# Order of dense matmul steps and score matmuls inside the attention head-pair loop

A Trainium2 kernel in raw Bass for eight cores, reviewed for correctness before it was run.

## The reference

~~~python
import numpy as np
import jax
import jax.numpy as jnp
def _softmax(x, axis=-1):
    return jax.nn.softmax(x, axis=axis)
def _gelu(x):
    return jax.nn.gelu(x, approximate=True)
def _silu(x):
    return jax.nn.silu(x)
def _sigmoid(x):
    return jax.nn.sigmoid(x)
def _layernorm(x, axis=-1, eps=1e-5):
    m = jnp.mean(x, axis=axis, keepdims=True)
    v = jnp.var(x, axis=axis, keepdims=True)
    return (x - m) / jnp.sqrt(v + eps)
def _scatter_add(tgt, idx, src, axis=0):
    return tgt.at[idx].add(src)
def _segment_sum(src, seg, n):
    return jax.ops.segment_sum(src, seg, n)
kernel_name = 'mk_sandwich_d1_jaxref_1024_27425e'
def setup_inputs(seed: int = 0):
    np.random.seed(seed)
    _w = jnp.asarray
    def _L0_attn_setup():
        import jax, jax.numpy as jnp
        import numpy as np
        NUM_HEADS = 16
        WINDOW = 256
        def _sliding_window_attn(x, wq, wk, wv, wo):
            B, S, D = x.shape
            H, W = (NUM_HEADS, WINDOW)
            Dh = D // H
            nb = S // W
            def proj(w):
                y = (x @ w.T).reshape(B, nb, W, H, Dh)
                return y.transpose(0, 3, 1, 2, 4)
            q = proj(wq)
            k = proj(wk)
            v = proj(wv)
            zpad = jnp.zeros((B, H, 1, W, Dh), dtype=x.dtype)
            kpad = jnp.concatenate([zpad, k], axis=2)
            vpad = jnp.concatenate([zpad, v], axis=2)
            k2 = jnp.concatenate([kpad[:, :, :-1], kpad[:, :, 1:]], axis=3)
            v2 = jnp.concatenate([vpad[:, :, :-1], vpad[:, :, 1:]], axis=3)
            scores = jnp.einsum('bhjqd,bhjkd->bhjqk', q, k2) / jnp.sqrt(jnp.asarray(Dh, dtype=x.dtype))
            qi = jnp.arange(W)[:, None]
            ki = jnp.arange(2 * W)[None, :]
            band = (ki >= qi + 1) & (ki <= qi + W)
            kpos_ok = (jnp.arange(nb)[:, None, None] - 1) * W + ki[None] >= 0
            mask = band[None] & kpos_ok
            neg = jnp.finfo(scores.dtype).min
            scores = jnp.where(mask[None, None], scores, neg)
            attn = jax.nn.softmax(scores, axis=-1)
            out = jnp.einsum('bhjqk,bhjkd->bhjqd', attn, v2)
            out = out.transpose(0, 2, 3, 1, 4).reshape(B, S, D)
            return out @ wo.T
        key = jax.random.key(seed)
        k1, k2, k3, k4, k5 = jax.random.split(key, 5)
        B, S, D = (2, 4096, 1024)
        scale = 0.02
        return {'x': jax.random.normal(k1, (B, S, D), dtype=jnp.float32), 'wq': jax.random.normal(k2, (D, D), dtype=jnp.float32) * scale, 'wk': jax.random.normal(k3, (D, D), dtype=jnp.float32) * scale, 'wv': jax.random.normal(k4, (D, D), dtype=jnp.float32) * scale, 'wo': jax.random.normal(k5, (D, D), dtype=jnp.float32) * scale}
    _L0_attn_in = _L0_attn_setup()
    def _L0_ffn_setup():
        import jax, jax.numpy as jnp
        import numpy as np
        INPUT_SIZE = 1024
        OUTPUT_SIZE = 1024
        key = jax.random.key(seed)
        kx, kt, kp, ktn, kpn = jax.random.split(key, 5)
        x = jax.random.normal(kx, (8, 2048, INPUT_SIZE), dtype=jnp.float32)
        theta = jax.random.normal(kt, (INPUT_SIZE, OUTPUT_SIZE), dtype=jnp.float32) * 0.02
        phi = jax.random.normal(kp, (INPUT_SIZE, OUTPUT_SIZE), dtype=jnp.float32) * 0.02
        theta_noise = jax.random.normal(ktn, (INPUT_SIZE, OUTPUT_SIZE), dtype=jnp.float32) * 0.01
        phi_noise = jax.random.normal(kpn, (INPUT_SIZE, OUTPUT_SIZE), dtype=jnp.float32) * 0.01
        return {'x': x, 'theta': theta, 'phi': phi, 'theta_noise': theta_noise, 'phi_noise': phi_noise}
    _L0_ffn_in = _L0_ffn_setup()
    _d = {
        "L0_attn_x": _L0_attn_in["x"],
        "L0_attn_wq": _L0_attn_in["wq"],
        "L0_attn_wk": _L0_attn_in["wk"],
        "L0_attn_wv": _L0_attn_in["wv"],
        "L0_attn_wo": _L0_attn_in["wo"],
        "L0_ffn_theta": _L0_ffn_in["theta"],
        "L0_ffn_phi": _L0_ffn_in["phi"],
        "L0_ffn_theta_noise": _L0_ffn_in["theta_noise"],
        "L0_ffn_phi_noise": _L0_ffn_in["phi_noise"],
    }
    _x0 = _d["L0_attn_x"]
    _d["L0_attn_x"] = jax.random.normal(jax.random.fold_in(jax.random.key(seed), 1), (16, 2048, 1024), dtype=_x0.dtype)
    del _x0
    return _d
def reference(L0_attn_x, L0_attn_wq, L0_attn_wk, L0_attn_wv, L0_attn_wo, L0_ffn_theta, L0_ffn_phi, L0_ffn_theta_noise, L0_ffn_phi_noise):
    def _L0_attn_ref(x, wq, wk, wv, wo):
        import jax, jax.numpy as jnp
        import numpy as np
        NUM_HEADS = 16
        WINDOW = 256
        def _sliding_window_attn(x, wq, wk, wv, wo):
            B, S, D = x.shape
            H, W = (NUM_HEADS, WINDOW)
            Dh = D // H
            nb = S // W
            def proj(w):
                y = (x @ w.T).reshape(B, nb, W, H, Dh)
                return y.transpose(0, 3, 1, 2, 4)
            q = proj(wq)
            k = proj(wk)
            v = proj(wv)
            zpad = jnp.zeros((B, H, 1, W, Dh), dtype=x.dtype)
            kpad = jnp.concatenate([zpad, k], axis=2)
            vpad = jnp.concatenate([zpad, v], axis=2)
            k2 = jnp.concatenate([kpad[:, :, :-1], kpad[:, :, 1:]], axis=3)
            v2 = jnp.concatenate([vpad[:, :, :-1], vpad[:, :, 1:]], axis=3)
            scores = jnp.einsum('bhjqd,bhjkd->bhjqk', q, k2) / jnp.sqrt(jnp.asarray(Dh, dtype=x.dtype))
            qi = jnp.arange(W)[:, None]
            ki = jnp.arange(2 * W)[None, :]
            band = (ki >= qi + 1) & (ki <= qi + W)
            kpos_ok = (jnp.arange(nb)[:, None, None] - 1) * W + ki[None] >= 0
            mask = band[None] & kpos_ok
            neg = jnp.finfo(scores.dtype).min
            scores = jnp.where(mask[None, None], scores, neg)
            attn = jax.nn.softmax(scores, axis=-1)
            out = jnp.einsum('bhjqk,bhjkd->bhjqd', attn, v2)
            out = out.transpose(0, 2, 3, 1, 4).reshape(B, S, D)
            return out @ wo.T
        return _sliding_window_attn(x, wq, wk, wv, wo)
    def _L0_ffn_ref(x, theta, phi, theta_noise, phi_noise):
        import jax, jax.numpy as jnp
        import numpy as np
        INPUT_SIZE = 1024
        OUTPUT_SIZE = 1024
        real = jnp.einsum('bti,io->bto', x, jnp.cos(theta + theta_noise))
        imag = jnp.einsum('bti,io->bto', x, jnp.sin(phi + phi_noise))
        return jnp.sqrt(real * real + imag * imag)
    x = L0_attn_x
    x = x + _layernorm(_L0_attn_ref(_layernorm(x, axis=-1), L0_attn_wq, L0_attn_wk, L0_attn_wv, L0_attn_wo), axis=-1)
    x = x + _layernorm(_L0_ffn_ref(_layernorm(x, axis=-1), L0_ffn_theta, L0_ffn_phi, L0_ffn_theta_noise, L0_ffn_phi_noise), axis=-1)
    return x
~~~

## The kernel before

This version passed the check below.

Parts that the change does not touch are left out, as marked.

~~~python
import contextlib
import numpy as np
import ml_dtypes
import concourse.bass as bass
import concourse.mybir as mybir
from concourse.bass_utils import run_bass_kernel_spmd
F32 = mybir.dt.float32
BF16 = mybir.dt.bfloat16
AF = mybir.ActivationFunctionType
ALU = mybir.AluOpType
AX = mybir.AxisListType
D = 1024
DH = 64
W = 256
KC = 8
HP = 8
EPS = 1e-5
NEG = -1.0e30
HALF_PI_REST = float(np.float64(np.pi / 2) - np.float64(np.float32(np.pi / 2)))
class Ctr:
    def __init__(self, sem):
        self.sem = sem
# ... lines 23 to 58 left out
def build_nc(seqs=2, nblk=8):
    NB = seqs * nblk
    T = NB * W
    nc = bass.Bass("TRN2", target_bir_lowering=False, dynamic_dma_scratch_size=1024)
    x_d = nc.dram_tensor("x", [T, D], F32, kind="ExternalInput").ap()
    y_d = nc.dram_tensor("y", [T, D], F32, kind="ExternalOutput").ap()
    w_d = [nc.dram_tensor(n, [D, D], F32, kind="ExternalInput").ap()
           for n in ["wkT", "wqT", "wvT", "woT"]]
    tr_d = [[nc.dram_tensor(n, [D, D], F32, kind="ExternalInput").ap() for n in p]
            for p in [["tha", "thb"], ["pha", "phb"]]]
    mask_d = nc.dram_tensor("mask", [128, 256], F32, kind="ExternalInput").ap()
    eye_d = nc.dram_tensor("eye", [128, 128], F32, kind="ExternalInput").ap()
    cst_d = nc.dram_tensor("cst", [128, 8], F32, kind="ExternalInput").ap()
    x2_d = nc.dram_tensor("x2", [T, D], F32).ap()
    trig_d = nc.dram_tensor("trig", [2, 2, 128, KC * D], BF16).ap()
    sums_d = nc.dram_tensor("sums", [2, 2, 128, 8192], BF16).ap()
    with contextlib.ExitStack() as ctx:
        E = ctx.enter_context
        wreg = [E(nc.sbuf_tensor(f"wreg{i}", [128, 16384], BF16)) for i in range(4)]
        x_sb = E(nc.sbuf_tensor("x_sb", [128, 2048], F32))
        xth = E(nc.sbuf_tensor("xth", [128, 2048], BF16))
        xtl = E(nc.sbuf_tensor("xtl", [128, 2048], BF16))
        q_sb = E(nc.sbuf_tensor("q_sb", [128, 2048], F32))
        k_sb = E(nc.sbuf_tensor("k_sb", [128, 4096], F32))
        v_sb = E(nc.sbuf_tensor("v_sb", [128, 4096], F32))
        p_sb = E(nc.sbuf_tensor("p_sb", [128, 1536], F32))
        pt_sb = E(nc.sbuf_tensor("pt_sb", [128, 1536], F32))
        aoh = E(nc.sbuf_tensor("aoh", [128, 2048], BF16))
        aol = E(nc.sbuf_tensor("aol", [128, 2048], BF16))
        o_sb = E(nc.sbuf_tensor("o_sb", [128, 1024], F32))
        r_sb = E(nc.sbuf_tensor("r_sb", [128, 2048], F32))
        xnh = E(nc.sbuf_tensor("xnh", [128, 2048], BF16))
        mask = E(nc.sbuf_tensor("mask_s", [128, 256], F32))
        eye = E(nc.sbuf_tensor("eye_s", [128, 128], F32))
        cst = E(nc.sbuf_tensor("cst_s", [128, 8], F32))
        stats = E(nc.sbuf_tensor("stats", [128, 224], F32))
        bank = [E(nc.psum_tensor(f"pb{i}", [128, 512], F32)) for i in range(8)]
        DB, SB, TB, AB = (0, 1), (2, 3, 4), (5, 6), 7
        def new(name):
            return Ctr(E(nc.semaphore(name)))
# ... lines 99 to 160 left out
        LN_X, LN_O, LN_M = 24, 64, (104, 144)
# ... lines 162 to 708 left out
                            c_xw[n], dst[:, c:c + w].rearrange("p (k t) -> p k t", t=128), src[:, c:c + w])
                tok["a_rows"] = tok["aw", 1]
                st["a_in"] = [tok["aw", 0], tok["aw", 1]]
            def turn_s(q):
                c = slice(q * 1024, (q + 1) * 1024)
                sp.wait(st["h", ("s", q)], st["l", ("s", q)])
                for dst, src in ((dsh, obf), (dsl, slo)):
                    tok["sw", q] = sp.turn(
                        c_xw[2 + q], dst[:, c].rearrange("p (k t) -> p k t", t=128), src[:, c])
            def ends():
                tok["s_rows"] = (tok["sw", 0], tok["sw", 1])
                for p in range(3):
                    tok["wx", b % 2, "a", p] = tok["aw", p // 2]
                for p in range(4):
                    tok["wx", b % 2, "s", p] = tok["sw", p // 2]
                if b + 1 < NB:
                    load_x(x2_d, b + 1, st["a_in"])
            return [lambda: stat(0), lambda: stat(1), rstd, lambda: app(0),
                    lambda: (app(1), high_a()), lambda: (sums12(), high_a2()),
                    lambda: (sums34(), high_s(0)), lambda: (low_a(), high_s(1)),
                    lambda: (low_a2(), turn_a()), lambda: (low_s(0), turn_s(0)),
                    lambda: (low_s(1), turn_s(1), ends())]
        def wino(b):
            par = b % 2
            bk, st = {}, {}
            def product(r, name, xp, wp):
                first = (r, name) not in bk
                if first:
                    bk[r, name] = dense_bank()
                    pe.wait(*bfree[bk[r, name]])
                bank_ = bank[bk[r, name]]
                kind, p = xp
                xh, xl = qrt[par][kind == "s"]
                pe.wait(tok["wx", par, kind, p], tok["wt", r])
                if wp[0] == "t":
                    pe.wait(tok["ws", r])
                t = None
                for kc in range(4):
                    c = p * 512 + kc * 128
                    if wp[0] == "t":
                        o = wp[1] * 2048 + kc * 512
                        ws_h, ws_l = (v[:, o:o + 512] for v in sums[r])
                    else:
                        ws_h, ws_l = (f(r, kc + 4 * wp[1], wp[2] * 512, 512) for f in (wh, wl))
                    for i, (a, w) in enumerate(three(xh[:, c:c + 128], xl[:, c:c + 128], ws_h, ws_l)):
                        f = lambda e, a=a, w=w, s=(first and kc == 0 and i == 0), z=(kc == 3 and i == 2): \
                            e.matmul(bank_[:], a, w, start=s, stop=z, skip_group_check=not first)
                        if kc == 3 and i == 2:
                            t = pe.inc(f)
                        else:
                            pe.do(f)
                return t
            def keep(r, name, n, t):
                ac.wait(t, tok.get(("hold", n)))
                src, dst = bank[bk[r, name]], hold[n]
                te = ac.inc(lambda e: e.activation(dst, src[:], AF.Copy))
                st["keep", n] = te
                return te
            def part(r, tt, nh):
                o = tt * 1024 + nh * 512
                return (sq, mg)[r][:, o:o + 512]
            def square(r, tt, nh, src, t):
                dst = part(r, tt, nh)
                ac.wait(t, tok.get(("mg", tt, nh)))
                te = ac.inc(lambda e: e.activation(dst, src, AF.Square))
                if r == 1:
                    later.extend(ln_m(b, tt, nh, nh != tt, dst, part(0, tt, nh), te))
                return te
            def total(r, name, n, tt, nh, t):
                dst, src = part(r, tt, nh), bank[bk[r, name]]
                dv.wait(t, st["keep", n], tok.get(("mg", tt, nh)))
                te = dv.inc(lambda e: e.tensor_tensor(dst, src[:], hold[n], ALU.add))
                tok["hold", n] = te
                square(r, tt, nh, dst, te)
                return te
            def p1(r):
                t = product(r, "a", ("a", 0), ("b", 0, 0))
                st["p1", r] = keep(r, "a", r, t)
            def p2(r):
                t = product(r, "c", ("a", 1), ("b", 1, 0))
                bfree[bk[r, "c"]] = (total(r, "c", r, 0, 0, t),)
            def p6(r):
                pe.wait(st["p1", r])
                t = product(r, "a", ("s", 1), ("t", T2))
                st["u2", r] = keep(r, "a", 2 + r, t)
            def p7(r):
                t = product(r, "b", ("s", 2), ("t", T3))
                st["p7", r] = keep(r, "b", r, t)
            def p5(r):
                pe.wait(st["u2", r])
                t = product(r, "a", ("s", 0), ("t", T1))
                st["c22", r] = total(r, "a", r, 1, 1, t)
            def p4(r):
                pe.wait(st["p7", r])
                t = product(r, "b", ("a", 2), ("t", T4))
                bfree[bk[r, "b"]] = (total(r, "b", 2 + r, 1, 0, t),)
            def p3(r):
                pe.wait(st["c22", r])
                t = product(r, "a", ("s", 3), ("b", 1, 1))
                bfree[bk[r, "a"]] = (square(r, 0, 1, bank[bk[r, "a"]][:], t),)
                tok["wino", par] = t
            return [lambda f=f, r=r: f(r) for f in (p1, p2, p6, p7, p5, p4, p3) for r in range(2)]
        def next_rows(b):
            if b + 1 < NB:
                xt_rows((b + 1) % 2, [tok.get(("f_pe", (b + 1) % 2)), tok["s", NB - 1, 7]])
                if b + 2 < NB:
                    load_x(x2_d, b + 2, [tok["xt_done"], tok["x2"]])
                load_resid2(b + 1)
        def run(steps, n):
            for _ in range(min(n, len(steps))):
                steps.pop(0)()
        f32o, f32w = wreg[3][:].bitcast(F32), wreg[2][:].bitcast(F32)
        st_a = [(f32o[:, i * 2048:(i + 1) * 2048], c_w[i]) for i in range(4)]
        st_b = [(f32w[:, i * 2048:(i + 1) * 2048], c_wb[i]) for i in range(4)]
        for c in range(4):
            weight_load(0, c, *st_a[c])
        for c in range(4):
            weight_load(1, c, *st_b[c])
        weight_hi(0, 0, st_a[0][0])
        for f in ln_x(False):
            f()
        weight_lo(0, 0, st_a[0][0])
        for f in range(4):
            xt_fill(f, ())
        load_x(x_d, 1, [tok["xt_pe"]])
        for c in range(4):
            if c > 0:
                weight_pair(0, c, st_a[c][0])
            weight_load(2, c, *st_a[c], tok["wc", 0, c])
        for c in range(4):
            weight_pair(1, c, st_b[c][0])
        first_kq(0)
        if NB > 1:
            for f in ln_x(False):
                f()
        st_o = [(r_sb[:], c_w[4]), (v_sb[:, 2048:4096], c_w[5])]
        for c in range(2):
            weight_load(3, c, *st_o[c])
        for c in range(4):
            weight_pair(2, c, st_a[c][0], tok["w", 1])
        first_kq(1)
        steps = v_steps(0, 0)
        run(steps, 2)
        scores(0, 0, 0)
        scores(0, 0, 1)
        run(steps, 2)
        later = []
        def wo_pair(c):
            weight_pair(3, c, st_o[c % 2][0], [x for i in range(4) for x in tok["wc", 2, i]])
            tok["wo_hi"], tok["wo_stage"] = tok["w", 3]
        later += [lambda: wo_pair(0), lambda: wo_pair(1)]
        later += [lambda c=c: weight_load(3, c, *st_o[c % 2], tok["wc", 3, c - 2]) for c in (2, 3)]
        later += [lambda: None, lambda: wo_pair(2), lambda: wo_pair(3)]
        pend, done = [], 5
        for g in range(NB):
            last = g == NB - 1
            for s in range(HP):
                dense = []
                if s == 0:
                    dense = v_steps(g, 1)
                    if g > 0:
                        dense += o_steps(g - 1, 0, 0) + o_steps(g - 1, 0, 1)
                    if not last:
                        nextkq = [f for m in range(8) for w in range(2) for f in kq_steps(g + 1, m, w)]
                    else:
                        pend = ffn(0)
                elif s == 1 and g > 0:
                    dense = o_steps(g - 1, 1, 0) + o_steps(g - 1, 1, 1)
                elif s < 7 and not last:
                    n = (5 if s < 5 else 6) if g == 0 else (7 if s in (2, 6) else 6)
                    dense, nextkq = nextkq[:n], nextkq[n:]
                elif last:
                    n = -(-len(pend) // (8 - s))
                    dense, pend = pend[:n], pend[n:]
                else:
                    dense = v_steps(g + 1, 0)
                def fill(f):
                    if s == 0 and g == 0 and NB > 1:
                        xt_fill(f, [tok.get(("v_pe", f))])
                def nxt(qs):
                    if s < 7:
                        scores(g, s + 1, qs)
                    elif not last:
                        scores(g + 1, 0, qs)
                def go(n):
                    if later:
                        later.pop(0)()
                    run(dense, n)
                per = {4: [1, 1, 1, 1, 0], 5: [1, 1, 1, 1, 1], 6: [1, 1, 1, 1, 2],
                       7: [1, 2, 1, 1, 2]}.get(len(dense), [2, 2, 2, 2, 2])
                if len(dense) == 4 and s in (2, 3, 4, 5, 6):
                    per = [1, 1, 1, 0, 1]
                transposes(g, s, 0)
                go(per[0])
                fill(0)
                nxt(0)
                go(per[1])
                transposes(g, s, 1)
                go(per[2])
                fill(1)
                nxt(1)
                go(per[3])
                fill(2)
                fill(3)
                if s == 0 and g > 0:
                    xt_rows(0, [tok["v", g, 1], tok["v_pe", 3]])
                evict = attend(g, s)
                if s > 1:
                    evict()
                go(per[4])
                if s == 1:
                    evict()
                if s == 0:
                    gone = [tok["xt_done"] if g > 0 else tok["xt_pe"]]
                    if g + 2 < NB:
                        load_x(x_d, g + 2, gone)
                    elif g + 2 == NB:
                        load_x(x2_d, 0, [*gone, tok["x2"]])
                    elif NB > 1:
                        load_x(x2_d, 1, [*gone, tok["x2"]])
                if s == 2 and g > 0:
                    chunks = range((g - 1) * 16 // (NB - 2), min(g * 16 // (NB - 2), 16))
                    for i in chunks:
                        later += trig_chunk(i)
                    done = 5 if len(chunks) < 2 else 6
                if s == done:
                    while later:
                        later.pop(0)()
                    load_res(g)
                if s == (2 if last else done) and NB > 1:
                    later += ln_x()
                if s == 7 and g == NB - 2:
                    load_trig([tok["trig_st"], tok["kq", 0, g + 1, 7], tok["kq", 1, g + 1, 7]])
                if s == 1 and last:
                    sp.wait(tok["v", g, 1])
                    load_resid2(0)
                if s == 6 and last:
                    while later:
                        later.pop(0)()
                    next_rows(0)
        load_sums(1, [tok["av_last"]])
        steps = ffn(1)
        run(steps, 3)
        for n, f in enumerate(o_steps(NB - 1, 0, 0) + o_steps(NB - 1, 0, 1)
                              + o_steps(NB - 1, 1, 0) + o_steps(NB - 1, 1, 1)):
            f()
            if later:
                later.pop(0)()
        load_sums(0, [tok["o_pe", NB - 1]])
        while later:
            run(steps, 1)
            later.pop(0)()
        turn["banks"] = DB + SB[:2]
        tok["wino", 0] = tok["wino", 1] = tok["o_pe", NB - 1]
        tok["s_rows"], tok["a_rows"] = (tok["x2"], tok["o_free"]), tok["xt_done"]
        rows = rows_parts(2)
        run(steps, len(steps) - 17)
        while steps:
            run(steps, 1)
            run(rows, 1)
            if later:
                later.pop(0)()
        turn["banks"] = tuple(range(8))
        for b in range(2, NB):
            load_resid2(b)
            rows = rows_parts(b + 1) if b + 1 < NB else []
            for n, f in enumerate(wino(b)):
                f()
                if later:
                    later.pop(0)()
                if n > 0:
                    run(rows, 1)
        while later:
            later.pop(0)()
        sp.wait(tok["y", 0], tok.get(("y", 1)))
        block = E(nc.Block())
        @block.sync
        def _(e):
            sp.emit(e)
        @block.tensor
        def _(e):
            pe.emit(e)
        @block.vector
        def _(e):
            dv.emit(e)
        @block.scalar
        def _(e):
            ac.emit(e)
        @block.gpsimd
        def _(e):
            po.emit(e)
    return nc
def _host_consts():
    qi = np.arange(128)[:, None]
    ki = np.arange(128)[None, :]
    mask = np.zeros((128, 256), dtype=np.float32)
    mask[:, 0:128] = np.where(ki >= qi + 1, 0.0, NEG)
    mask[:, 128:256] = np.where(ki <= qi, 0.0, NEG)
    eye = np.eye(128, dtype=np.float32)
    cst = np.zeros((128, 8), dtype=np.float32)
    cst[:, 0] = np.pi / 2
    cst[:, 2:4] = -0.5
    return mask, eye, cst
def make_in_map(x_shard, wq, wk, wv, wo, tha, thb, pha, phb):
    mask, eye, cst = _host_consts()
    return {
        "x": np.ascontiguousarray(x_shard.reshape(-1, D)),
        "wqT": np.ascontiguousarray(wq.T),
        "wkT": np.ascontiguousarray(wk.T),
        "wvT": np.ascontiguousarray(wv.T),
        "woT": np.ascontiguousarray(wo.T),
        "tha": np.ascontiguousarray(tha),
        "thb": np.ascontiguousarray(thb),
        "pha": np.ascontiguousarray(pha),
        "phb": np.ascontiguousarray(phb),
        "mask": mask, "eye": eye, "cst": cst,
    }
def kernel(L0_attn_x, L0_attn_wq, L0_attn_wk, L0_attn_wv, L0_attn_wo,
           L0_ffn_theta, L0_ffn_phi, L0_ffn_theta_noise, L0_ffn_phi_noise):
    x = np.asarray(L0_attn_x, dtype=np.float32)
    wq = np.asarray(L0_attn_wq, dtype=np.float32)
    wk = np.asarray(L0_attn_wk, dtype=np.float32)
    wv = np.asarray(L0_attn_wv, dtype=np.float32)
    wo = np.asarray(L0_attn_wo, dtype=np.float32)
    tha = np.asarray(L0_ffn_theta, dtype=np.float32)
    thb = np.asarray(L0_ffn_theta_noise, dtype=np.float32)
    pha = np.asarray(L0_ffn_phi, dtype=np.float32)
    phb = np.asarray(L0_ffn_phi_noise, dtype=np.float32)
    n_cores, seqs, nblk = 8, 2, 8
    nc = build_nc(seqs=seqs, nblk=nblk)
    in_maps = [make_in_map(x[c * seqs:(c + 1) * seqs], wq, wk, wv, wo,
                           tha, thb, pha, phb)
               for c in range(n_cores)]
    res = run_bass_kernel_spmd(nc, in_maps, core_ids=list(range(n_cores)))
    y = np.concatenate(
        [np.asarray(r["y"]).reshape(seqs, nblk * W, D) for r in res.results], axis=0)
    return y
~~~

## The change

The main loop interleaves attention for one head pair with chunks of projection or FFN work, so that TensorE stays busy while softmax runs on the other engines. This version issues the fourth dense chunk, `go(per[3])`, directly after `go(per[2])` and `fill(1)`. The second half of the next pair's scores, `nxt(1)`, then follows it. The aim is a longer dense run after the transposes and more time for the score banks and the softmax to drain.

~~~diff
--- before.py
+++ after.py
@@ -905,10 +905,10 @@
                 go(per[1])
                 transposes(g, s, 1)
                 go(per[2])
                 fill(1)
+                go(per[3])
                 nxt(1)
-                go(per[3])
                 fill(2)
                 fill(3)
                 if s == 0 and g > 0:
                     xt_rows(0, [tok["v", g, 1], tok["v_pe", 3]])
~~~

## The check

The check is the build for the chip, then a run in the instruction-level simulator with its race detector on. The run must end, and the outputs must be finite and agree with the reference within bounds. The ways it can end:

A. it passes
B. a data race: two accesses to the same memory (SBUF, PSUM or DRAM) that nothing orders, a PSUM bank conflict among them
C. a semaphore race: a wait that different increments can meet, or an increment or clear that is not ordered with a wait and can change what the wait sees
D. deadlock or hang: instructions wait on each other for ever, whether the build finds the cycle, the simulator stops, or the run times out
E. NaN or inf turns up in an output or on the way
F. wrong values: finite, but they differ from the reference by more than the check allows
G. a read of memory that was never written or still holds another tile's data, or an access out of bounds
H. the build refuses the kernel: no space, an operand or instruction that the hardware rules do not allow, or a check of the builder such as low-precision accumulation
I. the chip stops the program with an error

## The review, before the run

The kernel is raw Bass with hand-made tokens. A token exists only once its producer has been emitted, so moving a step across `scores` can change which reads its waits cover. The edit swaps the dense steps of `go(per[3])` (plus at most one `later` item) with `scores(g, s + 1, 1)` or `scores(g + 1, 0, 1)`.

**Buffers shared by the swapped parts.** `q_sb` is 2048 wide, which is 8 pairs × 256 tokens, so it has one slot. `k_sb` is 4096 wide, so it has two slots by block parity. Block g+1's K therefore lands where block g-1's K lies, and scores of block g still read that slot through the sliding window. For qs=1, queries 128..255 need keys 129..511 of the 512-key window. That includes prior-block columns 128..255 of the same pair. A projection step for (g+1, m) may overwrite K or Q of pair m only after `scores(g, m, 1)`.

**Counting `nextkq`.** It lists m in 0..7, w in 0..1. The slices are 7+6+6+6+7 = 32 for g>0 and 5·4+6·2 = 32 for g=0. That gives two steps per (m, w) and four per m. For each s, the step now ahead of `nxt(1)`, with g>0:
- s=2: steps 0..6, per `[1, 2, 1, 1, 2]`. The moved step is 4 (m=1), against scores of pair 3. Safe.
- s=3: steps 7..12. The moved step is 10 (m=2), against pair 4. Safe.
- s=4: steps 13..18. The moved step is 16 (m=4), against pair 5. Safe.
- s=5: steps 19..24. The moved step is 22 (m=5), against pair 6. Safe.
- s=6: steps 25..31. go0 takes 25, go1 takes 26 and 27, go2 takes 28, and go3 takes 29. Step 29 is m=7, w=0, second step, against `scores(g, 7, 1)`. Same pair.

For g=0, s=6 holds steps 26..31 with `[1, 1, 1, 1, 2]`, and again go3 is step 29.

Step 29 finishes K for pair 7 of block g+1 (`w_d` begins with `wkT`) and should carry the eviction into `k_sb`. Before the change it followed `scores(g, 7, 1)`. The eviction was then covered by a `tok["s", g, 7]` that included qs=1, or simply by waiting on a later matmul of the in-order PE.

Now the eviction is emitted first. Any token it can take covers at most qs=0. Its own matmul precedes the qs=1 score matmuls on PE. ACT or DVE may therefore write all 256 columns of pair 7 while PE reads columns 128..255 for qs=1. The qs=1 scores wait on older bank releases, not on this eviction, and the eviction cannot wait on them. The two accesses are unordered for g=1..6 and 9..14, where a prior block exists. If the two steps split tokens rather than the contraction, step 29 writes exactly columns 128..255 and the clash remains. If w=0 were Q, the single `q_sb` slot would clash instead.

**Checked and found safe.**
- s=7: `v_steps(g + 1, 0)` writes `v_sb`, which scores do not read; `attend` still follows go3.
- s=0, and s=1 with g>0: V and O steps touch neither q nor k. `fill(2)`, `fill(3)` and `xt_rows` still follow `go(per[3])`, so `v_pe` waits keep their producers.
- Last block: no `nextkq`. `next_rows(0)` runs at the end of s=6, after `scores(NB-1, 7, 1)`, so its `tok["s", NB - 1, 7]` is complete.
- PSUM: dense work uses banks 0 and 1, scores 2..4, transposes 5 and 6, attend 7; `bfree` guards dense reuse.
- Deadlock: tokens point only at earlier emitted increments, so emission order is a valid execution order.
- `later` items (weight pairs, trig chunks, layer norms) use other regions, and one per `go` is still popped.
- Shapes, dtypes and build rules are unchanged.

The least trusted place is `go(per[3])` at s=6 against `nxt(1)`. The body of `kq_steps` is not shown. A direct key lookup could raise at build, and a deferred eviction could rescue it. Otherwise the race detector should report `k_sb`, with wrong scores as the fallback symptom.

A 9%, B 75%, C 2%, D 3%, E 1%, F 6%, G 1%, H 3%, I 0%.

Forecast: B.

## The result

The version failed with a data race.

~~~text
RaceCondition: Single-core race (core 0)
WRITE(k_sb) without proper synchronization with prior op READ(k_sb) which is PE instruction #1723, but this WRITE is only synchronized with PE instructions through #1722.
Prior Instruction I-3012 :  PE Matmult out=[dt.float32@pb4_set:[[512, 128], [1, 384]]] in=[dt.float32@k_sb_set+3712:[[4096, 64], [1, 384]], dt.float32@q_sb_set+1920:[[2048, 64], [1, 128]]] start_tensor_calc=True stop_tensor_calc=True tile_size=(64, 128) tile_position=(0, 0)  update:S[s_pe]++1
Current Instruction I-23686 : ACT Activation out=[dt.float32@k_sb_set+3584:[[4096, 128], [1, 256]]] in=[dt.float32@pb0_set:[[512, 128], [1, 256]], 0, 1, 0] func=ActivationFunctionType.Copy  update:S[s_ac]++1
~~~

## The repair

A later version passed the same check. Against the failing version:

~~~diff
--- before.py
+++ after.py
@@ -892,18 +892,20 @@
                         scores(g + 1, 0, qs)
                 def go(n):
                     if later:
                         later.pop(0)()
                     run(dense, n)
                 per = {4: [1, 1, 1, 1, 0], 5: [1, 1, 1, 1, 1], 6: [1, 1, 1, 1, 2],
                        7: [1, 2, 1, 1, 2]}.get(len(dense), [2, 2, 2, 2, 2])
                 if len(dense) == 4 and s in (2, 3, 4, 5, 6):
                     per = [1, 1, 1, 0, 1]
+                if s == 6 and not last:
+                    per = [1, 1, 1, 1, 3]
                 transposes(g, s, 0)
                 go(per[0])
                 fill(0)
                 nxt(0)
                 go(per[1])
                 transposes(g, s, 1)
                 go(per[2])
                 fill(1)
                 go(per[3])
~~~

## Why

**The fault.** The change puts `go(per[3])` ahead of `nxt(1)`. At s = 6 of a block that is not the last, `nxt(1)` is `scores(g, 7, 1)`, the second query half of pair 7. The dense work in that trip is the tail of `nextkq`, the K and Q projections of block g+1.

**The arithmetic.** The slices for g > 0 are 7 + 6 + 6 + 6 + 7 = 32 steps. The list runs over 8 values of m and 2 of w, so this fits two steps per (m, w). At s = 6, steps 25 to 31 remain and `per` is `[1, 2, 1, 1, 2]`. `go(per[2])` takes step 28 and `go(per[3])` takes step 29. These would be the two halves of the K projection for pair 7, since `w_d` starts with `wkT`. Step 29 then carries the copy from PSUM into `k_sb`. `kq_steps` is left out, so this split is inferred.

**The message.**
- The write is an ACT Copy from `pb0` to `k_sb+3584`, 256 columns on 128 partitions. 3584 is 7 × 512, so pair 7 owns columns 3584 to 4095, apparently as two block slots of 256.
- The read is a matmul of 384 columns from 3712, which is 3584 + 128. Its other operand is `q_sb+1920`, which is 7 × 256 + 128: pair 7, queries 128 to 255.
- The two overlap on columns 3712 to 3839. They hold the upper half of the previous block's keys, which the sliding window still needs. Block g+1 reuses that slot.

The write is ordered after PE #1722 only, and the read is #1723. That fits a copy that waits on its own projection matmul, with the score matmul issued next on PE. In the version before, step 29 followed `nxt(1)`. Waiting on its matmul would then also cover the score reads, because PE completes matmuls in program order.

Blocks 0 and 8 have no previous block in their sequence. Their second-half scores should therefore read only the current slot (`scores` is left out), while the new K goes into the other one.

**The repair.** `if s == 6 and not last:` with `per = [1, 1, 1, 1, 3]` re-deals the trip. For g > 0, `go` takes step 25, then 26, 27 and 28. `nxt(1)` comes next, and the final `go(per[4])` takes 29, 30 and 31. The K copy of pair 7 is again tied to a matmul that PE runs after the scores. This is a real ordering, and it does not merely silence the check. The Q steps 30 and 31 were behind `nxt(1)` in the failing version too.

For g = 0 there are six steps, 26 to 31. `run` takes at most what is left, so step 29 still precedes `nxt(1)`. That is harmless, because block 0 has no earlier keys in the slot being written.

The repair leaves `go(per[3])` ahead of `nxt(1)` and passes, so the swap at the other values of s is not the fault. In those trips the moved step belongs to a pair whose scores are already issued, or, as far as the printed code shows, touches neither `q_sb` nor `k_sb`.

**Not settled.** The message shows one clash. Neither its g nor the other affected trips are printed. The exact wait of the copy is also in omitted lines. The output values of the failing version are unknown.

## On a chip

It could do harm on a chip: ScalarE may overwrite old keys of pair 7 before TensorE has streamed them, which would give wrong scores; nothing printed suggests that an error would be raised. The Trainium skill's architecture page says that engines run in parallel and are ordered only by semaphores. How often the write would win is not run.

## The review in hindsight

The review was right in cause and letter. The deciding step was the deal of `nextkq` at s = 6: "Step 29 is m=7, w=0, second step, against `scores(g, 7, 1)`. Same pair." It then saw that "Its own matmul precedes the qs=1 score matmuls on PE", which #1722 against #1723 fits. The predicted overlap, previous-block columns 128..255 of pair 7, is columns 3712 to 3839.

One flaw is real. The review limits the clash to "g=1..6 and 9..14, where a prior block exists". Block 7 has a prior block, block 6, and `not last` holds at g = 7. Block 8 has the parity of block 6, so its K lands in the slot that block 7's scores still read. The range by the review's own rule is 1..7 and 9..14.

## What to carry to other kernels

When a producer step moves ahead of a consumer in hand-synchronised code, list which steps each trip really deals out, and compare the buffer slot they write with what the moved-over consumer still reads. A wait on the producer's own matmul covers the reads of matmuls issued earlier on PE, which completes matmuls in program order, and by itself covers none that are issued after it. Check the trip in which the two indices meet, here pair 7 on both sides, since every other trip may be safe.
